# A change to a kernel

A Trainium2 kernel in raw Bass. Each change is traced through the code before it is run; then its result is given, and at the end why.

## The inputs

The reference program's inputs, by name, type and shape:

~~~text
x: float32 [4, 1024, 256]
ctx_1024: float32 [4, 77, 256]
mask_BxS2_ik1: int32 [4, 77]
g_xattn: float32 [2]
g_ffn: float32 [2]
L0_ffn_gate_w: float32 [8, 256]
L0_ffn_gate_b: float32 [8]
L0_ffn_w1: float32 [8, 256, 256]
L0_ffn_b1: float32 [8, 256]
L0_ffn_w3: float32 [8, 256, 256]
L0_ffn_b3: float32 [8, 256]
L0_ffn_w2: float32 [8, 256, 256]
L0_ffn_b2: float32 [8, 256]
L0_ffn_ws1: float32 [512, 256]
L0_ffn_bs1: float32 [512]
L0_ffn_ws3: float32 [512, 256]
L0_ffn_bs3: float32 [512]
L0_ffn_ws2: float32 [256, 512]
L0_ffn_bs2: float32 [256]
L1_xattn_Wq: float32 [256, 16]
L1_xattn_bq: float32 [16]
L1_xattn_Wk: float32 [256, 16]
L1_xattn_bk: float32 [16]
L1_xattn_Wv: float32 [256, 16]
L1_xattn_bv: float32 [16]
L1_xattn_Wo: float32 [256, 256]
L1_xattn_bo: float32 [256]
L1_ffn_w_gate: int32 [768, 256]
L1_ffn_w_up: int32 [768, 256]
L1_ffn_w_down: int32 [256, 768]
~~~

## The kernel

This version passes the check below. Parts that the changes do not touch are left out, as marked.

~~~python
from contextlib import ExitStack
import concourse.bass as bass
from concourse import mybir
B, S, D, KV = 4, 1024, 256, 77
NE, F = 8, 256
SF, LF = 512, 768
DH, NH = 16, 16
P = 128
KD = D // P
T = B * S
GT = 4
NG = T // (P * GT)
# ... lines 13 to 20 left out
P2 = 2 * P
# ... lines 22 to 26 left out
NL = HALVED // GB
EPS = 1e-5
NEG = -1e30
# ... lines 30 to 35 stand in the diff
F32 = mybir.dt.float32
F32R = mybir.dt.float32r
BF16 = mybir.dt.bfloat16
F16 = mybir.dt.float16
I32 = mybir.dt.int32
U32 = mybir.dt.uint32
def flamingo_kernel(nc, i, out):
    ctx = ExitStack()
    with ctx:
        sems = {}
        def sem(name):
            if name not in sems:
                sems[name] = ctx.enter_context(nc.semaphore(name))
            return sems[name]
        start = (nc.sbuf_base + 31) // 32 * 32
        class Area:
            def __init__(self, at, end):
                self.at, self.end = at, end
            def put(self, name, shape, dt):
                n = 1
                for s in shape[1:]:
                    n *= s
                size = (n * (2 if dt in (BF16, F16) else 4) + 31) // 32 * 32
                t = nc.alloc_sbuf_tensor_at(name, shape, dt, offset=self.at).ap()
                self.at += size
                assert self.at <= self.end, (name, self.at, self.end)
                return t
            def put_turned(self, name, shape):
                at = self.at
                plain = self.put(name, shape, F32)
                return plain, Area(at, self.at).put(f"{name}r", shape, F32R)
        top = nc.sbuf_usable_end // 32 * 32
        keep = Area(start, top)
# ... lines 69 to 84 left out
        halfpow = keep.put("halfpow", [P, 8], F32)
        row_of = keep.put("row_of", [3, 3], F32)
        expert_no = keep.put("expert_no", [P, NE], F32)
        expert_row = keep.put("expert_row", [P, NE], F32)
        tile_no = keep.put("tile_no", [NE, NP], F32)
# ... lines 90 to 96 stand in the diff
        cnt_i = keep.put("cnt_i", [NE, 3], I32)
        cnt_f = keep.put("cnt_f", [NE, 2], F32)
        pairs_to = keep.put("pairs_to", [NE, 2], F32)
# ... lines 100 to 108 left out
        padpos = keep.put("padpos", [1, NE], I32)
        rank_base = keep.put("rank_base", [P, NE], BF16)
        pos_all = keep.put("pos_all", [P, NG, 2, GT], F32)
        expert_all = keep.put("expert_all", [P, NG, 2, GT], F32)
        out_row = keep.put("out_row", [P, NG, 2, GT], U32)
        row_shift = keep.put("row_shift", [P, NE], F32)
# ... lines 115 to 125 stand in the diff
        area_s = wa.at
        wsh = wa.put("wsh", [P, 6, 512], F32R)
        wsl = wa.put("wsl", [P, 6, 512], F32R)
        area_b = wa.at
        w1 = Area(area_b, top)
        xin, xinr = zip(*(w1.put_turned(f"xin{p}", [P, GT, D]) for p in range(2)))
        ctxC = w1.put("ctxC", [P, KD, B, KV], F32)
        mean_of = w1.put("mean_of", [P, P], F32)
# ... lines 134 to 170 left out
        w0 = Area(area_b2, top)
# ... lines 172 to 176 left out
        maski = w0.put("maski", [1, B * KV], I32)
        ints = w0.put("ints", [P, P], I32)
        gains_raw = w0.put("gains_raw", [P, 4], F32)
        assert w0.at <= w1.at
        cb = Area(area_b, area_b2)
        b13 = cb.put("b13", [P, NE, 2 * F], F32)
        b2 = cb.put("b2", [P, NE, D], F32)
        c2 = Area(area_b2, top)
        wint = c2.put("wint", [P, 9, 512], F16)
        m4Th = [c2.put(f"m4Th{c}", [P, KD, GT * P], F16) for c in range(GB)]
        m4Tl = [c2.put(f"m4Tl{c}", [P, KD, GT * P], F16) for c in range(GB)]
        cx = Area(area_x, area_y)
        yg = [cx.put(f"yg{p}", [P, 2, D], F32) for p in range(3)]
# ... lines 190 to 197 stand in the diff
        area_c = c2.at
        c2.at = area_c + 8192
        area_e = c2.at
        lnT = [[c2.put(f"lnT0{q}", [P, KD, GT * P], F32R) for q in "hl"]]
        c1 = Area(area_c, area_e)
# ... lines 203 to 205 left out
        w13_size, w2_size = KD * 2 * F * 4, KD * D * 4
        ck = Area(area_a + 6 * w13_size, area_a + NE * w13_size)
# ... lines 208 to 216 left out
        ck2 = Area(area_a + 2 * NE * w13_size + 6 * w2_size, area_a + 2 * NE * w13_size + NE * w2_size)
        wo = ck2.put("wo", [P, KD, D], F32)
        b13r = ck2.put("b13r", [NE, 2 * F], F32)
# ... lines 220 to 254 left out
        bank = ctx.enter_context(nc.psum_tensor("bank", [P, 8, 512], F32))
        xs = nc.dram_tensor("rows_by_expert", [ROWS, D], F32, kind="Internal").ap()
        ys = nc.dram_tensor("expert_out", [NT * P, D], F32, kind="Internal").ap()
        xmid = nc.dram_tensor("x_shared", [T, D], F32, kind="Internal").ap()
# ... lines 259 to 263 left out
        late_rows = nc.dram_tensor("late_rows", [NL, 2, P, KD * GT * P], F32, kind="Internal").ap()
# ... lines 265 to 283 left out
            b = 6 if f == NG else full_pair(f, 2)
            return bank[:, b + h, :].rearrange("p (j d) -> p j d", j=2)
        def last_pair(n, m):
# ... lines 287 to 292 stand in the diff
            return KINDS[u] == "P"
        def tile_slot(u):
            n = KINDS[:u].count(KINDS[u])
            return n if pair(u) else NP + n
# ... lines 297 to 311 left out
        def _(sp):
            def small(dst, src, name="small_in"):
                sp.dma_start(dst, src).then_inc(sem(name), 16)
# ... lines 315 to 318 left out
            def load_expert(e):
                c = e % 3
                sp.wait_ge(sem(f"low_done{c}"), e // 3 + 2)
                src = i["wexp"][bass.ds(e * (3 * P) + 2 * P, P), :]
                sp.dma_start(stage[c], src).then_inc(sem(f"stage_in{c}"), 16)
# ... lines 324 to 327 left out
            def store_late(f):
# ... lines 329 to 331 left out
                for q, part in enumerate((n2Th, n2Tl)):
                    dst = late_rows[f // GB, q].rearrange("p (k n) -> p k n", k=KD)[:, :, here]
                    sp.dma_start(dst, part[:, :, half].bitcast(F32)).then_inc(sem("n2T_out"), 16)
# ... lines 335 to 348 left out
            small(maski, i["mask"].rearrange("b s -> (b s)").unsqueeze(0), "mask_in")
# ... lines 350 to 357 left out
            for dst, src in ((wk.rearrange("p k j -> p (k j)"), "wk"), (wv.rearrange("p k j -> p (k j)"), "wv"),
                             (wqT, "wqT"), (wo.rearrange("p k j -> p (k j)"), "wo"), (bqk, "bqk"), (bvr, "bv")):
                small(dst, i[src], "l1_in")
            small(b13r, i["b13"], "l1_in")
# ... lines 362 to 364 left out
            def step(g, p, load=True):
                if g - 1 < HALVED:
                    store_late(g - 1)
                if g + 1 < NG:
# ... lines 369 to 374 stand in the diff
            load_expert(1)
            step(1, 1)
            sp.wait_ge(sem("filled"), 3)
            small(vo0[96:97, :, :], i["bo"].unsqueeze(1).broadcast_to([1, B, D]), "bo_in")
            for g in range(2, NG):
                step(g, g % 2, load=(g + 2 < NG))
                if g < 6:
                    spare = xs[SPARE + (g - 2) * 2 * P:SPARE + (g - 1) * 2 * P, :].rearrange("(a p) d -> p a d", p=P)
                    small(spare, zeros.unsqueeze(1).broadcast_to([P, 2, D]), "spare_out")
                if g == 5:
                    sp.wait_ge(sem("setup_copied"), 7)
# ... lines 386 to 391 left out
            for e in range(NE):
                row = sp.value_load(padpos[0:1, e:e + 1], min_val=0, max_val=SPARE - P)
                sp.dma_start(xs[bass.ds(row, P), :], zeros).then_inc(sem("pad_out"), 16)
            def rows_of_unit(t, u, which):
                n, at = P2 if pair(u) else P, tile_slot(u)
# ... lines 397 to 402 left out
            def load_tile(u):
                src = rows_of_unit(xs, u, 0)
                if u >= 4:
                    sp.wait_ge(sem("tx_done"), u - 3)
                sp.dma_start(tile_of(xg[u % 4], u), src).then_inc(sem(f"tile_in{u % 4}"), 16)
            def load_weights(u):
                at, c = tile_slot(u), u % 3
                e = sp.value_load(tile_expert[0:1, at:at + 1], min_val=0, max_val=NE - 1)
                src = i["wexp"][bass.ds(e * (3 * P), 2 * P), :].rearrange("(k p) n -> p k n", k=KD)
                if u >= 3:
                    sp.wait_ge(sem("low_done0"), EARLY[0] + u - 2)
                sp.dma_start(wraw[c], src).then_inc(sem(f"stage_in{c}"), 16)
            def store_tile(u):
                dst = rows_of_unit(ys, u, 1)
                sp.wait_ge(sem("y_sum_done"), u + 1)
                sp.dma_start(dst, tile_of(yg[u % 3], u)).then_inc(sem(f"tile_out{u % 3}"), 16)
            sp.wait_ge(sem("l1_out"), 64)
            sp.wait_ge(sem("table_done"), 1)
            load_weights(0)
            sp.wait_ge(sem("table_done"), 3)
# ... lines 423 to 465 left out
            def load_a(b):
                if b >= 3:
                    sp.wait_ge(sem("out_done"), 4 * (b - 2))
                src = xmid[b * S:(b + 1) * S, :].rearrange("(c p j) d -> p c j d", c=GB, p=P)
                sp.dma_start(xa[b % 3], src).then_inc(sem(f"xa_in{b % 2}"), 16)
# ... lines 471 to 494 left out
        def _(pool):
            def chained(ins):
                pool_count[0] += 1
                ins.then_inc(sem("pool_const"), 1)
                pool.wait_ge(sem("pool_const"), pool_count[0])
# ... lines 500 to 519 left out
            def rstd_first(g):
# ... lines 521 to 523 left out
                pool.tensor_scalar(ve[0], mv[0][:, :, 1], EPS, None, ALU.add).then_inc(sem("var0"), 1)
# ... lines 525 to 528 left out
                pool.tensor_tensor(rstd1[g % 2], ve[0], halfpow[:, 0:GT], ALU.pow).then_inc(sem("rstd0"), 1)
            def rstd_second(g):
# ... lines 531 to 533 left out
                pool.tensor_tensor(rstd2, ve[1], halfpow[:, 0:GT], ALU.pow).then_inc(sem("rstd1"), 1)
# ... lines 535 to 537 left out
            def rstd_half(h):
                n = slice(2 * h, 2 * h + 2)
                pool.wait_ge(sem("var1"), 2 * h + 1)
                pool.tensor_tensor(rstd2[:, n], ve[1][:, n], halfpow[:, n], ALU.pow).then_inc(sem("rstd1"), 1)
# ... lines 542 to 544 left out
            def shared_low(c, n):
                pool.wait_ge(sem(f"high_done{c % 3}"), n)
                pool.tensor_tensor(wsl[:, c, :], stage[c % 3], wsh[:, c, :], ALU.subtract).then_inc(sem(f"low_done{c % 3}"), 1)
            def scatter(f, p, ks=(0, 1), tiles=range(GT)):
                pool.wait_ge(sem("pos_done"), f + 1)
                for k in ks:
                    for j in tiles:
                        pool.indirect_dma_start(
                            out=xs, out_offset=bass.IndirectOffsetOnAxis(ap=pos[p][:, k, j:j + 1], axis=0),
                            in_=n2[p][:, j, :], in_offset=None).then_inc(sem(f"scattered{p}"), 16)
            def step(g, p, more=True):
# ... lines 556 to 558 left out
                scatter(f, 1 - p, (0,), first)
                scatter(f, 1 - p, (0,), second)
                if more:
# ... lines 562 to 567 stand in the diff
            rstd_half(0)
            rstd_first(1)
            shared_low(4, 2)
# ... lines 571 to 637 left out
            def rstd3(which, u, used):
# ... lines 639 to 641 left out
                pool.tensor_scalar(ve3[which][:, r_], mv3[which][:, r_, 1], EPS, scaled, ALU.add, ALU.mult).then_inc(sem(f"var{which}"), 1)
# ... lines 643 to 710 left out
            rstd3(0, 6, "n3_done")
            rstd3(0, 7, "n3_done")
            rstd3(1, 6, "n4_done")
# ... lines 714 to 721 stand in the diff
            def expert_high(g):
                if g >= 6:
                    act.wait_ge(sem("setup_copied"), 8)
                    act.wait_ge(sem("l1_out"), 64)
                stage_high(g % 3, w2h[:, g, :], g // 3 + 3)
            def ln2_apply(g, p, tiles=range(GT)):
# ... lines 728 to 730 left out
                for j in tiles:
                    act.activation(n2[p][:, j, :], x1[p][:, j, :], ACT.Identity, bias=nb2[:, j:j + 1],
                                   scale=rstd2[:, j:j + 1]).then_inc(sem("n2_done"), 1)
            def t1_copy(g, banks=(4, 5), ks=range(KD)):
                act.wait_ge(sem("s_done"), halves(g - 1))
                for k in ks:
                    act.wait_ge(sem("t1_done"), KD * g + k + 1)
                    copy(n1T[:, k, :], bank[:, banks[k], :]).then_inc(sem("n1T_done"), 1)
            def t1_copy_half(h):
                act.wait_ge(sem("t1_done"), h + 1)
                copy(n1T[:, :, 2 * h * P:(2 * h + 2) * P], bank[:, 4 + h, :].rearrange("p (k n) -> p k n", k=KD))\
                    .then_inc(sem("n1T_done"), 1)
            def softmax(g, tiles=range(GT)):
# ... lines 744 to 746 left out
                for j in tiles:
                    act.activation(probs[:, j, :], bank[:, 6, j * P:j * P + KV], ACT.Exp, bias=negmax[:, j:j + 1],
                                   scale=rstd1[g % 2][:, j:j + 1], accum_out=psums[:, j:j + 1]).then_inc(sem("probs_done"), 1)
            def softmax_half(h):
                act.wait_ge(sem("negmax_done"), 2 * h + 2)
                for j in range(2 * h, 2 * h + 2):
                    act.activation(probs[:, j, :], bank[:, 6 - 4 * h, (j % 2) * P:(j % 2) * P + KV], ACT.Exp,
                                   bias=negmax[:, j:j + 1], scale=rstd1[0][:, j:j + 1],
                                   accum_out=psums[:, j:j + 1]).then_inc(sem("probs_done"), 1)
            def pt_copy(g):
                act.wait_ge(sem("pv_done"), GT * g)
                act.wait_ge(sem("pt_done"), halves(g))
                copy(probsT, bank[0:KV, 7, :]).then_inc(sem("probsT_done"), 1)
            def pt_copy_half(h):
                act.wait_ge(sem("pt_done"), h + 1)
                copy(probsT[:, 2 * h * P:(2 * h + 2) * P], bank[0:KV, 2 if h else 7, 0:2 * P]).then_inc(sem("probsT_done"), 1)
# ... lines 763 to 769 left out
            def hidden_high(f, m):
# ... lines 771 to 774 left out
                copy(hh[:, m, n], sil[m % 2][:, n]).then_inc(sem("hh_done"), 1)
            def t2_copy(g, ks=range(KD)):
                act.wait_ge(sem("t2_done"), halves(g))
                act.wait_ge(sem("n2T_out"), 32 * min(g, HALVED))
                for k in ks:
                    copy(n2Th[:, k, :], bank[:, 4 + k, :]).then_inc(sem("n2Th_done"), 1)
# ... lines 781 to 784 left out
            def logit_copy(f):
# ... lines 786 to 788 left out
                copy(logitT, bank[0:2 * NE, 7, :]).then_inc(sem("logitT_done"), 1)
# ... lines 790 to 792 left out
            def keys_copy():
                act.wait_ge(sem("setup_mm"), 1)
                act.activation(kT.rearrange("j b s -> j (b s)"), bank[0:DH, 2, 0:B * KV], ACT.Identity, bias=bqk[:, 1:2])\
                    .then_inc(sem("setup_copied"), 1)
                act.activation(vT.rearrange("j b s -> j (b s)"), bank[:, 7, 0:B * KV], ACT.Identity, bias=bvr)\
                    .then_inc(sem("setup_copied"), 1)
            def queries_copy():
                act.wait_ge(sem("setup_mm"), 2)
                for m in range(KD):
                    copy(kq0[:, m, :, :].rearrange("p b s -> p (b s)"), bank[:, piece_bank(2, m), 0:B * KV])\
                        .then_inc(sem("setup_copied"), 1)
                copy(kb0, bank[0:KV, piece_bank(2, 1), 400:400 + B]).then_inc(sem("setup_copied"), 1)
            def outs_copy(h):
                act.wait_ge(sem("setup_mm"), 3 + h)
                act.wait_ge(sem("filled"), 3)
                copy(vo0[0:KV, 2 * h:2 * h + 2, :].rearrange("p b d -> p (b d)"), bank[0:KV, piece_bank(3 + h, 0), :])\
# ... lines 809 to 815 stand in the diff
                silu(f, 0)
                if g > 1:
                    pt_copy(g)
# ... lines 819 to 842 left out
                t2_copy(g, (1,))
                if nxt:
                    softmax(g + 1, first)
# ... lines 846 to 851 stand in the diff
                             (bs13.rearrange("p a m -> p (a m)"), i["bs13"]), (bs2f, i["bs2"].partition_broadcast(3))):
                act.dma_start(dst, src).then_inc(sem("small_in"), 16)
            t1_copy_half(0)
# ... lines 855 to 871 left out
            ln2_apply(0, 0, range(2, GT))
            pt_copy(1)
            t2_copy_half(1)
# ... lines 875 to 885 stand in the diff
            silu(f, 1)
            hidden_high(f, 1)
            silu(f, 2)
            hidden_high(f, 2)
# ... lines 890 to 910 stand in the diff
                    act.wait_ge(sem("hb_done"), tile_slot(u) - NP + 1)
                    act.activation(hb[u % 2][:, 0:F], hb[u % 2][:, 0:F], ACT.Silu).then_inc(sem("silu2_done"), 1)
            def high_of(u):
                if u >= 2:
# ... lines 915 to 921 stand in the diff
            def out_copy(u):
                n = D * (2 if pair(u) else 1)
# ... lines 924 to 926 left out
                copy(yg[u % 3].rearrange("p j d -> p (j d)")[:, 0:n], bank[:, 6 + u % 2, 0:n]).then_inc(sem("y_done"), 1)
            act.wait_ge(sem("table_done"), 3)
# ... lines 929 to 944 left out
            def norm(which, u, src, dst, done, tiles):
                act.wait_ge(sem(f"shift{which}"), which * (NG + 1) + u + 1)
                for j in tiles:
                    m = u % GB * GT + j
                    act.activation(dst[:, j, :], src[:, j, :], ACT.Identity, bias=nb3[which][:, m:m + 1],
                                   scale=rs3[which][:, m:m + 1]).then_inc(sem(done), 1)
# ... lines 951 to 958 left out
            def copy_n3(u, ks=range(KD)):
                if u >= GB:
                    act.wait_ge(sem("s3_done"), u - 1)
                for k in ks:
                    act.wait_ge(sem("t3_done"), KD * u + k + 1)
                    copy(n3T[:, k, u % GB, :], bank[:, 4 + 2 * (u % GB) + k, :]).then_inc(sem("n3T_done"), 1)
            def softmax3(b):
# ... lines 966 to 970 left out
                for c in range(GB):
                    act.activation(attnT[0:KV, c, :], bank[0:KV, 4 + c, :], ACT.Exp, scale=0.25, bias=sbias[:, 1:2],
                                   accum_out=ssum2[:, c:c + 1]).then_inc(sem("attn_done"), 1)
            def copy_n4(u, ks=range(KD)):
# ... lines 975 to 979 left out
                for k in ks:
                    copy(m4Th[u % GB][:, k, :], bank[:, 6 - 2 * (u % GB) + k, :]).then_inc(sem("n4Th_done"), 1)
            def silu3(b, c, m):
# ... lines 983 to 988 left out
                act.activation(sl3[n % 3], bank[:, last_pair(b * GB + c, m), :], ACT.Silu, scale=DEQ / ROW_SCALE).then_inc(sem("sl3_done"), 1)
            def high3(b, c, m):
# ... lines 991 to 996 left out
                copy(g3h[:, m, :], sl3[n % 3]).then_inc(sem("g3h_done"), 1)
# ... lines 998 to 1003 left out
            def late_high(v, m):
# ... lines 1005 to 1007 left out
                copy(lhh[:, m, :], lsil[m % 2]).then_inc(sem("hh_done"), 1)
# ... lines 1009 to 1114 left out
        def _(pe):
# ... lines 1116 to 1146 left out
                    pe.wait_ge(sem("setup_copied"), 2)
# ... lines 1148 to 1150 left out
            def values(g, b, tiles=range(GT)):
                pe.wait_ge(sem("probsT_done"), halves(g))
                pe.wait_ge(sem("n2Tl_done"), KD * g if g > 1 else 1)
                for j in tiles:
                    mm(bank[:, 4 + j // 2, (j % 2) * D:(j % 2 + 1) * D], probsT[:, j * P:(j + 1) * P],
                       ctxr[:, bass.ds(b, 1), :].rearrange("s a d -> s (a d)"), start=True, stop=True).then_inc(sem("pv_done"), 1)
# ... lines 1157 to 1185 left out
            def up(f, m, between=None):
# ... lines 1187 to 1191 left out
                if m == 2 and f <= 5:
                    pe.wait_ge(sem("setup_copied"), (2, 2, 5, 6, 7, 8)[f])
# ... lines 1194 to 1272 left out
            def rank(f):
# ... lines 1274 to 1280 left out
                mm(o, onesb, rank_base.unsqueeze(1).broadcast_to([P, GT, NE]), start=False, stop=True).then_inc(sem("rank_done"), 1)
# ... lines 1282 to 1288 left out
            def queries():
                pe.wait_ge(sem("setup_copied"), 2)
                pe.wait_ge(sem("shared_done"), pairs(2))
                for m in range(KD):
                    mm(bank[:, piece_bank(2, m), 0:B * KV], wqT[:, m * P:(m + 1) * P], kT.rearrange("j b s -> j (b s)"), start=True, stop=True)
                for b in range(B):
                    last = mm(bank[0:KV, piece_bank(2, 1), 400 + b:401 + b], kT[:, b, :], bqk[:, 0:1], start=True, stop=True)
                last.then_inc(sem("setup_mm"), 1)
            def outs(h):
                pe.wait_ge(sem("bias_ready"), 3)
                pe.wait_ge(sem("shared_done"), pairs(3 + h))
                for b in (2 * h, 2 * h + 1):
                    o = bank[0:KV, piece_bank(3 + h, 0), (b % 2) * D:(b % 2 + 1) * D]
                    last = mm(o, vT[:, b, :], wo[:, 0, :], start=True, stop=True)
                last.then_inc(sem("setup_mm"), 1)
# ... lines 1304 to 1309 stand in the diff
            def step(g, b, bn, p, nxt=True):
                f = g - 1
                up(f, 0)
# ... lines 1313 to 1466 left out
                    pe.wait_ge(sem("xTl_done"), u - 1)
# ... lines 1468 to 1478 left out
                pe.wait_ge(sem("low_done0"), EARLY[0] + u + 1)
                pe.wait_ge(sem("xTl_done"), u + 1)
# ... lines 1481 to 1483 left out
                    pe.wait_ge(sem("hb_done"), tile_slot(u - 2) - NP + 1)
# ... lines 1485 to 1508 left out
                pe.wait_ge(sem("hTl_done"), u + 1)
# ... lines 1510 to 1518 left out
            pe.wait_ge(sem("table_done"), 3)
            experts = {0: expert_of(0)}
# ... lines 1521 to 1539 left out
                    pe.wait_ge(sem("hTl_done"), NU)
                    pe.wait_ge(sem("hb_done"), NS)
# ... lines 1542 to 1556 left out
                    pe.wait_ge(sem("xTl_done"), NU)
# ... lines 1558 to 1711 left out
        def _(dve):
            tt, ts, stt, cp = dve.tensor_tensor, dve.tensor_scalar, dve.scalar_tensor_tensor, dve.tensor_copy
            count = [0]
            def chained(ins):
                count[0] += 1
                ins.then_inc(sem("dve_const"), 1)
                dve.wait_ge(sem("dve_const"), count[0])
# ... lines 1719 to 1776 left out
            def residual_half(h):
                dve.wait_ge(sem("pscale_done"), 2 * h + 2)
                dve.wait_ge(sem("pv_done"), 2 * h + 2)
                for j in range(2 * h, 2 * h + 2):
                    stt(x1[0][:, j, :], bank[:, 4 + h, (j % 2) * D:(j % 2 + 1) * D], pscale[:, j:j + 1], xin[0][:, j, :],
                        ALU.mult, ALU.add).then_inc(sem("x1_done"), 1)
            def ln2_stats_half(h):
# ... lines 1784 to 1792 left out
                ts(ve[1][:, n], mv[1][:, n, 1], EPS, None, ALU.add).then_inc(sem("var1"), 1)
                ts(negm[:, n], mv[1][:, n, 0], -1.0, None, ALU.mult).then_inc(sem("var1"), 1)
# ... lines 1795 to 1799 left out
            def residual1(g, p, turns, tiles=range(GT)):
# ... lines 1801 to 1803 left out
                for j in tiles:
                    dve.wait_ge(sem("pv_done"), GT * g + (j // 2 + 1) * 2)
                    stt(x1[p][:, j, :], bank[:, 4 + j // 2, (j % 2) * D:(j % 2 + 1) * D], pscale[:, j:j + 1], xin[p][:, j, :],
                        ALU.mult, ALU.add).then_inc(sem("x1_done"), 1)
# ... lines 1808 to 1814 left out
            def t2_low(g, ks=range(KD)):
                for k in ks:
                    dve.wait_ge(sem("n2Th_done"), KD * g + k + 1)
                    tt(n2Tl[:, k, :], bank[:, 4 + k, :], n2Th[:, k, :], ALU.subtract).then_inc(sem("n2Tl_done"), 1)
# ... lines 1819 to 1831 left out
            def route_a(f):
                dve.wait_ge(sem("gate_done"), f + 1)
                parts = bank[:, 7, 0:2 * GT * NE].rearrange("p (j q e) -> p j q e", j=GT, q=2)
                tt(logit, parts[:, :, 1, :], gbias.unsqueeze(1).broadcast_to([P, GT, NE]), ALU.add).then_inc(sem("logit_done"), 1)
                dve.wait_ge(sem("logit_done"), 2 * f + 1)
                tt(logit, parts[:, :, 0, :], logit, ALU.add).then_inc(sem("logit_done"), 1)
# ... lines 1838 to 1843 left out
            def route_a2(f):
# ... lines 1845 to 1847 left out
                tt(dlog[:, :, NE:NE + 1], top8[:, :, 1:2], m0, ALU.subtract).then_inc(sem("dlog_done"), 1)
            def route_b(f):
                dve.wait_ge(sem("topi_done"), GT * (f + 1))
                for k in range(2):
                    tt(onehot[:, k, :, :], expert_no.unsqueeze(1).broadcast_to([P, GT, NE]),
                       top8i[:, :, k:k + 1].broadcast_to([P, GT, NE]), ALU.is_equal).then_inc(sem("onehot_done"), 1)
# ... lines 1854 to 1857 left out
                tt(routed, onehot[:, 0, :, :], onehot[:, 1, :, :], ALU.add).then_inc(sem("routed_done"), 1)
            def route_c(f):
                dve.wait_ge(sem("elog_done"), f + 1)
                dve.tensor_reduce(esum, elog[:, :, 0:NE], AX.X, ALU.add).then_inc(sem("weights_step"), 1)
                dve.wait_ge(sem("weights_step"), 4 * f + 1)
                dve.reciprocal(esum, esum).then_inc(sem("weights_step"), 1)
                dve.wait_ge(sem("weights_step"), 4 * f + 2)
                ts(gatew[:, 0, :], esum, gains[:, 2:3], None, ALU.mult).then_inc(sem("weights_step"), 1)
# ... lines 1866 to 1870 left out
            def route_d(f):
                dve.wait_ge(sem("rank_done"), f + 1)
                tt(rrow, bank[:, 7, 0:GT * NE].rearrange("p (j e) -> p j e", j=GT),
                   expert_row.unsqueeze(1).broadcast_to([P, GT, NE]), ALU.add).then_inc(sem("rrow_done"), 1)
                dve.tensor_reduce(rsum, routed.rearrange("p j e -> p e j"), AX.X, ALU.add).then_inc(sem("rsum_done"), 1)
            def route_d2(f, p, turns):
# ... lines 1877 to 1880 left out
                tt(rank_base, rank_base, rsum, ALU.add).then_inc(sem("base_done"), 1)
# ... lines 1882 to 1884 left out
                with nc.allow_low_precision(reason="sums of whole numbers below 2^24, converted at the end"):
                    dve.tensor_reduce(pos[p], rsel, AX.X, ALU.add).then_inc(sem("pos_done"), 1)
# ... lines 1887 to 1889 left out
            def step(g, p, nxt=True, more=True):
# ... lines 1891 to 1924 left out
                if g == 2:
                    dve.wait_ge(sem("l1_in"), 16 * 7)
                    tt(wo[:, 0, :], wo[:, 0, :], wo[:, 1, :], ALU.add).then_inc(sem("bias_ready"), 1)
                if g == 3:
                    chained(tt(next_less, ident[0:NE, 1:NE + 1], ident[0:NE, 0:NE], ALU.subtract))
                    chained(ts(next_less[:, NE - 1:NE], next_less[:, NE - 1:NE], -1.0, None, ALU.add))
# ... lines 1931 to 1936 stand in the diff
            chained(dve.memset(barred, 0.0))
            chained(dve.memset(row_of[:, 0:2], 0.0))
            chained(dve.memset(row_of[:, 2:3], 1.0))
# ... lines 1940 to 1943 left out
            for h in range(2):
# ... lines 1945 to 1950 left out
                if h == 0:
                    dve.wait_ge(sem("ctx_mean"), 1)
                    tt(ctxC[:, :, 0, :], ctxT[:, 0, :, :], bank[:, 6, 0:KV].unsqueeze(1).broadcast_to([P, KD, KV]), ALU.subtract)\
                        .then_inc(sem("ctx_centred"), 1)
                    dve.wait_ge(sem("mask_in"), 16)
                    ts(barred[0:1].rearrange("p b s -> p (b s)"), maski, 0.0, NEG, ALU.is_equal, ALU.mult)\
# ... lines 1957 to 1965 left out
            tt(gw[:, :, NE:2 * NE], gwf, gw[:, :, 0:NE], ALU.subtract).then_inc(sem("bias_ready"), 1)
            chained(ts(fgain, gains[:, 3:4], DEQ * DEQ / (ROW_SCALE * HID_SCALE), None, ALU.mult))
            dve.memset(rank_base, 0.0).then_inc(sem("base_done"), 1)
            def shared_bias():
# ... lines 1970 to 1975 left out
                stt(bs2[0:3, :], part[2], row_of[:, 2:3], pick, ALU.mult, ALU.add).then_inc(sem("bias_ready"), 1)
# ... lines 1977 to 1986 left out
            for k in range(KD):
                tt(ctxC[:, k, 1:B, :], ctxT[:, 1:B, k, :], bank[:, 3, 0:(B - 1) * KV].rearrange("p (b s) -> p b s", b=B - 1),
                   ALU.subtract).then_inc(sem("ctx_centred"), 1)
# ... lines 1990 to 2000 left out
            def tile_counts():
                dve.wait_ge(sem("count_mm"), 1)
                tt(padpos, bank[0:1, 7, 8:8 + NE], expert_row[0:1], ALU.add).then_inc(sem("padpos_done"), 1)
# ... lines 2004 to 2007 left out
            def tile_shift():
                dve.wait_ge(sem("tiles_done"), 1)
                ts(shift8, cnt_f[:, 0:1], -float(P), float(RC), ALU.mult, ALU.add).then_inc(sem("ge_done"), 1)
            def split_tiles():
                dve.wait_ge(sem("count_mm"), 2)
                chained(ts(pairs_to, bank[0:NE, 7, 0:2], float(NP), None, ALU.min))
                chained(ts(pair_rows, pairs_to[:, 0:1], pairs_to[:, 1:2], float(P2), ALU.subtract, ALU.mult))
                stt(rest_rows, cnt_f[:, 0:1], float(P), pair_rows, ALU.mult, ALU.subtract).then_inc(sem("tiles_done"), 1)
            def pair_steps():
                ts(ge_in[:, 0:NP], tile_no, pairs_to[:, 0:1], None, ALU.is_ge).then_inc(sem("ge_done"), 1)
                ts(pair_step, pair_rows, -1.0, float(RC), ALU.mult, ALU.add).then_inc(sem("ge_done"), 1)
                dve.wait_ge(sem("tiles_done"), 2)
                chained(tt(rest_gap, row_gap, rest_rows, ALU.subtract))
            def shift_kept():
                dve.wait_ge(sem("count_mm"), 2)
                stt(row_shift, bank[:, 6, 16:16 + NE], float(P), expert_row, ALU.mult, ALU.subtract)\
                    .then_inc(sem("row_shift_done"), 1)
            def single_steps():
                dve.wait_ge(sem("count_mm"), 3)
                cp(rest_to, bank[0:NE, 7, 40:41])
                chained(tt(rest_step[:, 0:1], bank[0:NE, 7, 41:42], rest_gap, ALU.add))
                ts(ge_in[:, NP:NU], tile_no[:, 0:NS], float(P), rest_to, ALU.mult, ALU.is_ge)
                tt(rest_step[:, 1:2], rest_step[:, 0:1], shift8, ALU.subtract).then_inc(sem("ge_done"), 1)
            def tile_tables():
                dve.wait_ge(sem("count_mm"), 4)
                ts(tile_expert, bank[0:1, 7, 64:64 + NU], float(NE - 1), None, ALU.min).then_inc(sem("table_done"), 1)
# ... lines 2034 to 2042 stand in the diff
            hidden_low(f, 0)
            split_tiles()
# ... lines 2045 to 2049 left out
            hidden(f, 2)
            hidden_low(f, 2)
            hidden(f, 3)
# ... lines 2053 to 2081 stand in the diff
                tt(hb[p][:, 0:F], hb[p][:, 0:F], hb[p][:, F:2 * F], ALU.mult).then_inc(sem("hid_done"), 1)
            def hidden_low_of(u):
# ... lines 2084 to 2090 stand in the diff
            dve.wait_ge(sem("setup_copied"), 8)
            dve.wait_ge(sem("table_done"), 3)
            rows_low(0)
# ... lines 2094 to 2113 left out
            def x2(u, ks=(0, 1), tiles=range(GT)):
# ... lines 2115 to 2120 left out
                for k in ks:
                    for j in tiles:
                        if k:
                            dve.wait_ge(sem("x2a_done"), u * GT + j + 1)
                        stt(rows_of(u)[:, j, :], yr[:, c, k, j, :], gate_all[:, u, k, j:j + 1], rows_of(u)[:, j, :],
                            ALU.mult, ALU.add).then_inc(sem("x2b_done" if k else "x2a_done"), 1)
# ... lines 2127 to 2146 left out
            def score_max(b):
# ... lines 2148 to 2155 left out
                tt(sbias[:, 0:1], smax, kbias[:, b:b + 1], ALU.add).then_inc(sem("smax_step"), 1)
                dve.wait_ge(sem("smax_step"), 5 * b + 4)
                stt(sbias[:, 1:2], kbias[:, b:b + 1], 1.0, sbias[:, 0:1], ALU.mult, ALU.subtract).then_inc(sem("smax_step"), 1)
                dve.wait_ge(sem("smax_step"), 5 * b + 5)
                ts(sbias[:, 1:2], sbias[:, 1:2], 0.25, None, ALU.mult).then_inc(sem("sbias_done"), 1)
            def scaled_values(b):
                dve.wait_ge(sem("attn_done"), GB * (b + 1))
                tt(ssum, ssum2[:, 0:1], ssum2[:, 1:2], ALU.add).then_inc(sem("vscale_step"), 1)
                dve.wait_ge(sem("vscale_step"), 3 * b + 1)
                dve.reciprocal(ssum, ssum).then_inc(sem("vscale_step"), 1)
                dve.wait_ge(sem("vscale_step"), 3 * b + 2)
                ts(vscale[0:KV, :], ssum, gains[0:KV, 1:2], None, ALU.mult).then_inc(sem("vscale_step"), 1)
# ... lines 2168 to 2170 left out
                ts(vob, vo[0:97, b, :], vscale, None, ALU.mult).then_inc(sem("vob_done"), 1)
# ... lines 2172 to 2187 left out
            def hidden3(b, c, m):
                n = (b * GB + c) * ML + m
                dve.wait_ge(sem("sl3_done"), n + 1)
                stt(sl3[n % 3], bank[:, last_pair(b * GB + c, m) + 1, :], HID_SCALE, sl3[n % 3], ALU.mult, ALU.mult).then_inc(sem("g3_done"), 1)
            def low3(b, c, m):
                n = (b * GB + c) * ML + m
                dve.wait_ge(sem("g3h_done"), n + 1)
                tt(g3l[:, m, :], sl3[n % 3], g3h[:, m, :], ALU.subtract).then_inc(sem("low3_done"), 1)
# ... lines 2196 to 2212 left out
            def late_low(v, m):
                dve.wait_ge(sem("hh_done"), MS * (NG + v) + m + 1)
                tt(lhl[:, m, :], lsil[m % 2], lhh[:, m, :], ALU.subtract).then_inc(sem("hl_done"), 1)
# ... lines 2216 to 2395 left out
def kernel(**inputs):
# ... lines 2397 to 2406 left out
    wexp = np.stack([np.stack([w13[e, :P], w13[e, P:], slices(w2[e].T)]) for e in range(NE)])
# ... lines 2408 to 2443 left out
~~~

## The check

Each version is built for the chip and then run in the instruction-level simulator with its race detector on. The run must end, and the outputs must be finite and agree with the reference within bounds. A version can fail by a data race, a semaphore race, a deadlock, NaN or inf, wrong values, a read of memory that it has not written, or a refusal by the build. The simulator fills memory that was never written with NaN and refuses most reads of bytes that still belong to an earlier tile.

## Change 1, to the kernel above

~~~diff
--- before.py
+++ after.py
@@ -30,6 +30,9 @@
 DEQ = 1.0 / 127.0
 ROW_SCALE = 2.0 ** 11
 HID_SCALE = 2.0 ** -19
+LARGEST = 2.0 ** 15 / 16
+SMALLEST = 1e-30
+EXPONENT = 0x7F800000
 ALU = mybir.AluOpType
 ACT = mybir.ActivationFunctionType
 AX = mybir.AxisListType
@@ -90,7 +93,8 @@
         base_no = keep.put("base_no", [1, NU], F32)
         next_less = keep.put("next_less", [NE, NE], F32)
         row_gap = keep.put("row_gap", [NE, 1], F32)
-        b13c = keep.put("b13c", [P, 4, NE], F32)
+        b13c = keep.put("b13c", [P, 5, NE], F32)
+        wsum = b13c[:, 4, :]
         incl = keep.put("incl", [NE, NE], F32)
         excl = keep.put("excl", [NE, NE], F32)
         zeros = keep.put("zeros", [P, D], F32)
@@ -115,11 +119,18 @@
         gate_all = keep.put("gate_all", [P, NG, 2, GT], F32)
         tile_expert = keep.put("tile_expert", [1, NU], I32)
         tile_row = keep.put("tile_row", [1, 2, NU], I32)
+        wsq = keep.put("wsq", [P, NE], F32)
+        wpow = keep.put("wpow", [P, NE], F32)
+        wpow_i = Area(keep.at - NE * 4, keep.at).put("wpow_i", [P, NE], I32)
+        wscale = keep.put("wscale", [P, NE], F32)
+        unscale = keep.put("unscale", [P, NE], F32)
+        b3c = keep.put("b3c", [P, 2, NE], F32)
         area_a = keep.at
+        early = Area(area_a, top).put("early", [P, 2, KD, 2 * F], F32)
         wa = Area(area_a, top)
         wraw = [wa.put(f"wraw{p}", [P, KD, 2 * F], F32) for p in range(3)]
-        wph = [wa.put(f"wph{p}", [P, KD, 2 * F], F32R) for p in range(2)]
-        wpl = [wa.put(f"wpl{p}", [P, KD, 2 * F], F32R) for p in range(2)]
+        wph = [wa.put(f"wph{p}", [P, KD, 2 * F], F16) for p in range(2)]
+        wpl = [wa.put(f"wpl{p}", [P, KD, 2 * F], F16) for p in range(2)]
         wa.at = area_a + 2 * NE * KD * 2 * F * 4
         w2h = wa.put("w2h", [P, NE, KD * D], F32R)
         w2l = wa.put("w2l", [P, NE, KD * D], F32R)
@@ -190,8 +201,8 @@
         ct = Area(area_a + 8 * KD * 2 * F * 4, area_a + (2 * NE - 1) * KD * 2 * F * 4)
         xgr = [ct.put(f"xg{p}", [P, 2, D], F32R) for p in range(4)]
         xg = [t.bitcast(F32) for t in xgr]
-        xTh = [ct.put(f"xTh{p}", [P, KD * P2], F32R) for p in range(2)]
-        xTl = [ct.put(f"xTl{p}", [P, KD * P2], F32R) for p in range(2)]
+        xTh = [ct.put(f"xTh{p}", [P, KD * P2], F16) for p in range(2)]
+        xTl = [ct.put(f"xTl{p}", [P, KD * P2], F16) for p in range(2)]
         hb, hbr = zip(*(ct.put_turned(f"hb{p}", [P, 2 * F]) for p in range(2)))
         hTh = [ct.put(f"hTh{p}", [P, KD * P2], F32R) for p in range(2)]
         hTl = [ct.put(f"hTl{p}", [P, KD * P2], F32R) for p in range(2)]
@@ -287,6 +298,8 @@
             return 2 * ((n + m) % 2)
         def piece_bank(f, n):
             return (2 * (f % 2) + 2 + n) % 4
+        def early_of(g):
+            return range(g - 1, g) if g < 3 else range(2 * g - 4, 2 * g - 2) if g < 6 else range(0)
         def halves(g):
             return g + 2
         def pair(u):
@@ -369,6 +382,11 @@
                     load_expert(g + 1)
                 if load:
                     load_x(g + 2, p)
+                for at, e in enumerate(early_of(g)):
+                    if early_of(g)[0]:
+                        sp.wait_ge(sem("norm_step"), early_of(g)[0])
+                    src = i["wexp"][e * (3 * P):e * (3 * P) + 2 * P, :].rearrange("(k p) n -> p k n", k=KD)
+                    sp.dma_start(early[:, at], src).then_inc(sem("early_in"), 16)
                 store_mid(g - 1, 1 - p)
             load_x(2, 0)
             load_expert(0)
@@ -562,6 +580,11 @@
                     rstd_first(g + 2)
                 scatter(f, 1 - p, (1,), first)
                 scatter(f, 1 - p, (1,), second)
+                if g == 6:
+                    pool.wait_ge(sem("setup_copied"), 8)
+                    pool.tensor_scalar(wpow, wsum, SMALLEST, None, ALU.max).then_inc(sem("norm_step"), 1)
+                    pool.wait_ge(sem("norm_step"), NE + 1)
+                    pool.tensor_tensor(wpow, wpow, halfpow[:, 0:NE], ALU.pow).then_inc(sem("norm_step"), 1)
             rstd_first(0)
             shared_low(0, 1)
             shared_low(1, 1)
@@ -714,8 +737,8 @@
             rstd3(1, 7, "n4_done")
         @block.scalar
         def _(act):
-            def copy(dst, src):
-                return act.activation(dst, src, ACT.Copy)
+            def copy(dst, src, scale=1.0):
+                return act.activation(dst, src, ACT.Copy, scale=scale)
             def stage_high(c, dst, n):
                 act.wait_ge(sem(f"stage_in{c}"), 16 * n)
                 copy(dst, stage[c]).then_inc(sem(f"high_done{c}"), 1)
@@ -809,7 +832,7 @@
                     .then_inc(sem("setup_copied"), 1)
             def biases_copy():
                 act.wait_ge(sem("setup_mm"), 5)
-                copy(b13c.rearrange("p m e -> p (m e)"), bank[:, piece_bank(5, 0), 0:4 * NE]).then_inc(sem("setup_copied"), 1)
+                copy(b13c.rearrange("p m e -> p (m e)"), bank[:, piece_bank(5, 0), 0:5 * NE]).then_inc(sem("setup_copied"), 1)
             def step(g, p, nxt=True):
                 f = g - 1
                 first, second = range(2), range(2, GT)
@@ -846,6 +869,10 @@
                 if nxt:
                     softmax(g + 1, second)
                 expert_high(g)
+                for at, e in enumerate(early_of(g)):
+                    act.wait_ge(sem("early_in"), 16 * (early_of(g)[-1] + 1))
+                    w = early[:, at].rearrange("p k n -> p (k n)")
+                    act.activation(w, w, ACT.Square, accum_out=wsq[:, e:e + 1]).then_inc(sem("norm_step"), 1)
             for dst, src in ((gains_raw[:, 0:2], i["g_xattn"].partition_broadcast(P)),
                              (gains_raw[:, 2:4], i["g_ffn"].partition_broadcast(P)),
                              (gbias, i["gate_b"].partition_broadcast(P)), (gwf.rearrange("p k e -> p (k e)"), i["gate_w"]),
@@ -875,11 +902,16 @@
             for g in range(1, NG):
                 step(g, g % 2, nxt=(g + 1 < NG))
             f = NG - 1
+            experts = {}
+            def scale_of(table, e):
+                return table[:, bass.ds(e, 1)]
             def weights_high(u):
+                at = tile_slot(u)
+                experts[u] = act.value_load(tile_expert[0:1, at:at + 1], min_val=0, max_val=NE - 1)
                 act.wait_ge(sem(f"stage_in{u % 3}"), 16 * (EARLY[u % 3] + u // 3 + 1))
                 if u >= 2:
                     act.wait_ge(sem("hm_done"), u - 1)
-                copy(wph[u % 2], wraw[u % 3]).then_inc(sem("high_done0"), 1)
+                copy(wph[u % 2], wraw[u % 3], scale_of(wscale, experts[u])).then_inc(sem("high_done0"), 1)
             logit_copy(f)
             silu(f, 0)
             hidden_high(f, 0)
@@ -890,21 +922,22 @@
             silu(f, 3)
             route_exp(f)
             hidden_high(f, 3)
+            act.wait_ge(sem("table_done"), 1)
+            act.wait_ge(sem("norm_step"), NE + 4)
             weights_high(0)
             def rows_high(u):
                 n = KD * (P2 if pair(u) else P)
                 act.wait_ge(sem("tx_done"), u + 1)
-                copy(xTh[u % 2][:, 0:n], bank[:, 4 + u % 2, 0:n]).then_inc(sem("xTh_done"), 1)
+                copy(xTh[u % 2][:, 0:n], bank[:, 4 + u % 2, 0:n], ROW_SCALE).then_inc(sem("xTh_done"), 1)
             def silu_of(u):
                 if pair(u):
-                    at = tile_slot(u)
-                    e = act.value_load(tile_expert[0:1, at:at + 1], min_val=0, max_val=NE - 1)
+                    at, e = tile_slot(u), experts[u]
                     act.wait_ge(sem("ha_done"), at + 1)
                     if u >= 2:
                         act.wait_ge(sem("hTl_done"), u - 1)
                     for m in range(2):
                         n = slice(m * P2, (m + 1) * P2)
-                        act.activation(hb[u % 2][:, n], bank[:, 2 * (u % 2), n], ACT.Silu,
+                        act.activation(hb[u % 2][:, n], bank[:, 2 * (u % 2), n], ACT.Silu, scale=scale_of(unscale, e),
                                        bias=b13c[:, m:m + 1, bass.ds(e, 1)].rearrange("p m e -> p (m e)"))\
                             .then_inc(sem("silu2_done"), 1)
                 else:
@@ -915,7 +948,7 @@
                     act.wait_ge(sem("y_mm_done"), u - 1)
                 if pair(u):
                     act.wait_ge(sem("h2_done"), 2 * (tile_slot(u) + 1))
-                    copy(hTh[u % 2], hb[u % 2]).then_inc(sem("hTh_done"), 1)
+                    copy(hTh[u % 2], hb[u % 2], scale_of(unscale, experts[u])).then_inc(sem("hTh_done"), 1)
                 else:
                     act.wait_ge(sem("th_done"), tile_slot(u) - NP + 1)
                     copy(hTh[u % 2][:, 0:KD * P], bank[:, 6 + u % 2, KD * P:2 * KD * P]).then_inc(sem("hTh_done"), 1)
@@ -1304,6 +1337,8 @@
             def biases():
                 pe.wait_ge(sem("l1_in"), 16 * 7)
                 pe.wait_ge(sem("shared_done"), pairs(5))
+                pe.wait_ge(sem("norm_step"), NE)
+                mm(bank[:, piece_bank(5, 0), 4 * NE:5 * NE], mean_of, wsq, start=True, stop=True)
                 for m in range(4):
                     last = pe.transpose(bank[:, piece_bank(5, 0), m * NE:(m + 1) * NE], b13r[:, m * P:(m + 1) * P], ident[0:NE, 0:NE])
                 last.then_inc(sem("setup_mm"), 1)
@@ -1931,6 +1966,14 @@
                     chained(ts(row_gap, ident[0:NE, NE - 1:NE], float(NP * P2), float(RC), ALU.mult, ALU.add))
                     chained(ts(base_no[0:1, 0:NP], tile_no[0:1, :], float(P2), None, ALU.mult))
                     chained(ts(base_no[0:1, NP:NU], tile_no[0:1, 0:NS], float(P), None, ALU.mult))
+                if g == 7:
+                    dve.wait_ge(sem("norm_step"), NE + 2)
+                    chained(ts(wpow_i, wpow_i, EXPONENT, None, ALU.bitwise_and))
+                    chained(ts(wscale, wpow, LARGEST, None, ALU.mult))
+                    chained(ts(wpow, wscale, ROW_SCALE, None, ALU.mult))
+                    dve.reciprocal(unscale, wpow).then_inc(sem("norm_step"), 1)
+                    stt(b3c, b13c[:, 2:4, :], ROW_SCALE, wscale.unsqueeze(1).broadcast_to([P, 2, NE]), ALU.mult, ALU.mult)\
+                        .then_inc(sem("norm_step"), 1)
             chained(dve.memset(ones3, 0.0))
             chained(dve.memset(ones3[0:3, :], 1.0))
             chained(dve.memset(bs2, 0.0))
@@ -2034,9 +2077,15 @@
                 for q in range(2):
                     tt(tile_row[0:1, q, :], bank[0:1, 7, 128 + 64 * q:128 + 64 * q + NU], base_no, ALU.add)\
                         .then_inc(sem("table_done"), 1)
+            experts = {}
+            def scale_of(table, e):
+                return table[:, bass.ds(e, 1)]
             def weights_low(u):
+                at = tile_slot(u)
+                experts[u] = dve.value_load(tile_expert[0:1, at:at + 1], min_val=0, max_val=NE - 1)
                 dve.wait_ge(sem("high_done0"), EARLY[0] + u + 1)
-                tt(wpl[u % 2], wraw[u % 3], wph[u % 2], ALU.subtract).then_inc(sem("low_done0"), 1)
+                stt(wpl[u % 2], wraw[u % 3], scale_of(wscale, experts[u]), wph[u % 2], ALU.mult, ALU.subtract)\
+                    .then_inc(sem("low_done0"), 1)
             hidden(f, 0)
             tile_counts()
             tile_shift()
@@ -2053,29 +2102,31 @@
             hidden_low(f, 3)
             shift_kept()
             route_c(f)
+            dve.wait_ge(sem("table_done"), 1)
+            dve.wait_ge(sem("norm_step"), NE + 4)
             weights_low(0)
             shared_out(f, 1, (0,))
             shared_out(f, 1, (1,))
             def rows_low(u):
                 n = KD * (P2 if pair(u) else P)
                 dve.wait_ge(sem("xTh_done"), u + 1)
-                tt(xTl[u % 2][:, 0:n], bank[:, 4 + u % 2, 0:n], xTh[u % 2][:, 0:n], ALU.subtract).then_inc(sem("xTl_done"), 1)
+                stt(xTl[u % 2][:, 0:n], bank[:, 4 + u % 2, 0:n], ROW_SCALE, xTh[u % 2][:, 0:n], ALU.mult, ALU.subtract)\
+                    .then_inc(sem("xTl_done"), 1)
             def gated(u):
-                at, p = tile_slot(u), u % 2
-                e = dve.value_load(tile_expert[0:1, at:at + 1], min_val=0, max_val=NE - 1)
+                e, p = experts[u], u % 2
                 dve.wait_ge(sem("hm_done"), u + 1)
                 if pair(u):
                     for m in range(2):
                         n = slice(m * P2, (m + 1) * P2)
                         dve.wait_ge(sem("silu2_done"), silus(u) + m + 1)
                         stt(hb[p][:, n], bank[:, 2 * p + 1, n],
-                            b13c[:, 2 + m:3 + m, bass.ds(e, 1)].rearrange("p m e -> p (m e)"), hb[p][:, n], ALU.add, ALU.mult)\
+                            b3c[:, m:m + 1, bass.ds(e, 1)].rearrange("p m e -> p (m e)"), hb[p][:, n], ALU.add, ALU.mult)\
                             .then_inc(sem("h2_done"), 1)
                 else:
                     if u >= 2:
                         dve.wait_ge(sem("hTl_done"), u - 1)
-                    tt(hb[p], bank[:, 2 * p, :], b13[:, bass.ds(e, 1), :].rearrange("p a n -> p (a n)"), ALU.add)\
-                        .then_inc(sem("hb_done"), 1)
+                    stt(hb[p], bank[:, 2 * p, :], scale_of(unscale, e), b13[:, bass.ds(e, 1), :].rearrange("p a n -> p (a n)"),
+                        ALU.mult, ALU.add).then_inc(sem("hb_done"), 1)
             def gated_single(u):
                 p = u % 2
                 dve.wait_ge(sem("silu2_done"), silus(u) + 1)
@@ -2084,7 +2135,7 @@
                 p = u % 2
                 dve.wait_ge(sem("hTh_done"), u + 1)
                 if pair(u):
-                    tt(hTl[p], hb[p], hTh[p], ALU.subtract).then_inc(sem("hTl_done"), 1)
+                    stt(hTl[p], hb[p], scale_of(unscale, experts[u]), hTh[p], ALU.mult, ALU.subtract).then_inc(sem("hTl_done"), 1)
                 else:
                     tt(hTl[p][:, 0:KD * P], bank[:, 6 + p, KD * P:2 * KD * P], hTh[p][:, 0:KD * P], ALU.subtract)\
                         .then_inc(sem("hTl_done"), 1)
~~~

### Trace

1. Hunks in order.
 - Constants: LARGEST = 2048, SMALLEST, EXPONENT.
 - `b13c` grows to [P,5,NE]; `wsum` is its plane 4.
 - `keep`: `wsq`, `wpow`, alias `wpow_i`, `wscale`, `unscale`, `b3c`; `early` overlays area_a; `wph`/`wpl` become F16.
 - `xTh`/`xTl` become F16.
 - `early_of(g)`.
 - sp: loads into `early`, semaphore `early_in`, waits on `norm_step`.
 - Pool g == 6: max and pow on `wpow`.
 - act: `copy` takes a scale; `biases_copy` takes 40 columns; Square with `accum_out`; scaled weight, row and hidden copies; `experts` dict.
 - PE `biases`: one more matmul and a wait on `norm_step`.
 - DVE g == 7: scale tables; scaled lows; `gated`, `hidden_low_of`.

2. `early_of`, with NG = 4096/512 = 8. g=1 gives {0}, g=2 {1}, g=3 {2,3}, g=4 {4,5}, g=5 {6,7}, g=6 and 7 empty. Every expert appears once. The printed sp and act calls of `step` begin at 1, so range(-1,0) is not used.

3. Is `early` overwritten while Square still reads it? The sp waits are: g=1 none, g=2 `norm_step` 1, g=3 2, g=4 4, g=5 6. Each equals the count of all Squares issued by earlier steps, so both halves are free. act waits `early_in` at 16, 32, 64, 96, 128, which is the full total issued up to that step. Two DMAs share the semaphore at g=3 to 5; the Trainium skill's DMA page warns that a partial count tells nothing about one transfer, but each wait here needs the full sum. Closed.

4. Shapes: `early[:, at]` is [P,2,512] and the source is 256 rows × 512 columns, rearranged to p k n. This matches the `load_weights` source. `accum_out=wsq[:, e:e+1]` has the form used for `psums`, and columns 0 to 7 are all written before PE reads them.

5. `norm_step` bookkeeping: act adds 8, Pool reaches 9 then 10, DVE's reciprocal and `stt` reach 11 and 12 = NE + 4. Pool begins only after `setup_copied` 8, which needs `setup_mm` 5, which needs PE past `norm_step` 8. DVE waits NE + 2 = 10. Every level has a single possible source, so no semaphore race is seen. `setup_copied` reaches 8 as 2 + 3 + 2 + 1.

6. Can the waits form a cycle? sp step g blocks on Squares at the end of act step g-1. Before that, sp step g has issued `store_late(g-1)` and `load_expert(g+1)`. act step g-1 needs `n2T_out` 32*(g-1) at most, whose stores stand at the head of sp step g-1, ahead of the blocked point. The x tile for g was loaded in sp step g-2, or, for g = 2, by `load_x(2, 0)` ahead of the steps. PE `biases` precedes the f = 5 use guarded by `(2, 2, 5, 6, 7, 8)[f]`, and act's Squares of experts 6 and 7 end act step 5. The exact call place of `biases` is left out. act waits `setup_copied` 8 in `expert_high(6)`, so its own `biases_copy` is issued by then. Pool's wait stands last in its step 6. No printed line makes a circle.

7. PSUM in `biases`: bank piece_bank(5,0) = 0. The matmul fills columns 32:40, then transposes fill 0:32. A later start flag clears bits over the bank, not data, by the Trainium skill's PSUM page, so the means survive. The increment on the last transpose covers the first matmul, as PE matmuls complete in order. `mean_of` and `wsq` are both F32. `mean_of` lies at area_b + 10656, under the later `b13`; `b13` also covers `xin`, still wanted by the last group, and its load is left out.

8. DVE g == 7: the `chained` calls wait after each op: and, wscale, wpow, then `unscale`. `b3c` reads `b13c[:, 2:4]` and `wscale`, the latter complete by its chained wait. `wpow_i` is 32 bytes starting at keep.at - 32, exactly `wpow`. Masking keeps a power of two. The bitwise immediate on I32 is legal raw bits.

9. Does F16 overflow? If `mean_of` holds 1/256 (its fill is left out), wsum = Σw²/256, so |w| ≤ 16·sqrt(wsum), and 2048 × rsqrt × that ≤ 2^15, under 65504. Rows are normalised, at most about 16, and ×2048 gives 32768. The low halves keep the residual near 22 bits in total.

10. Algebra: a pair bank holds 2048·wscale·(x·w). Silu uses scale = unscale plus the raw bias. The gate side adds `b3c` = bias·2048·wscale, so hb is scaled by 1/unscale; `hTh` copies with unscale and `hTl` subtracts from hb·unscale. Singles multiply the bank by unscale and add b13 before Silu, and their later copies stay unscaled. Both halves agree.

11. Who writes `experts[u]`? `weights_high(u)` and `weights_low(u)`, for all u, ahead of `silu_of` and `gated` of that u in data order. act reads `tile_expert` after `table_done` 1. On DVE, is `tile_tables()` called before the new wait? It must come before the old `table_done` 3 wait; lines between `hidden(f, 2)` and that wait show no call except possibly in left-out gaps, and five left-out lines follow `split_tiles()`, where the hidden(f,1) work and three table steps fit. No later gap lies before the wait. Closed.

12. Does `load_weights(0)` overwrite `early` too soon? `wraw[0]` and `wraw[1]` are its two halves. sp waits `table_done` 1, from DVE after g == 7, which follows `norm_step` 10, which follows all Squares. Ordered. Whether another early tenant sits in area_a to area_a + 8192 is left out; `ck` starts at +24576 and `ct` at +32768.

13. Operands: `stt` for `xTl` has one PSUM input. Matmul operands `xTh` and `wph` change to F16 together with their lows. A [P,1] scale on ACTIVATE is allowed by the Trainium skill's ScalarE page; for Copy in particular it does not say. Register-offset scalars were already used for `b13c`. The `keep` growth is 224 bytes against an unseen slack.

14. No fault follows from the printed lines. The riskiest new access is `early` over the `wraw` slots; the `norm_step` waits and `sp.wait_ge(sem("table_done"), 1)` close it. Residual risk lies in the unseen area_a tenants and the builder's view of a pointer scale on Copy. A pass is forecast.

Verdict before the run: it passes the check (chance of passing: 78 in 100).

### Result

The version read memory that it had not written, or went out of bounds.

~~~text
RuntimeError: Attempt to read data for sbuf tensor wpow_i_98 (id: 55) accessed memory that's potentially conflicting with
  - wpow_97 (line 62, 
~~~

## Trying a fix

The message, cut after "line 62,", refuses a read through `wpow_i_98` because its bytes potentially conflict with `wpow_97`. `Area(keep.at - NE * 4, keep.at).put("wpow_i", ...)` allocates a second tensor on exactly the 32 bytes of `wpow`. Pool's max and pow write those bytes as `wpow`; DVE then waits for `norm_step` NE + 2 and reads them as `wpow_i` in the `bitwise_and`. The order is sound, but the bytes still belong to `wpow`. Letting only that read pass would not do, since the result would be written as `wpow_i` and read by `ts(wscale, wpow, ...)`. A repair must give one tensor two dtypes, as `t.bitcast(F32)` does for `xg`. The declaration mends every use. `early` also overlays `wraw`, but each is filled by its own DMA before it is read.

~~~diff
--- before.py
+++ after.py
@@ -122,5 +122,5 @@
         wsq = keep.put("wsq", [P, NE], F32)
         wpow = keep.put("wpow", [P, NE], F32)
-        wpow_i = Area(keep.at - NE * 4, keep.at).put("wpow_i", [P, NE], I32)
+        wpow_i = wpow.bitcast(I32)
         wscale = keep.put("wscale", [P, NE], F32)
         unscale = keep.put("unscale", [P, NE], F32)
~~~

Pool's writes, the mask in place and the reads for `wscale` now all name the tensor `wpow`, so no second owner of those bytes exists. The view keeps the shape [P, NE] and the address, the space total is unchanged, and the `norm_step` and `chained` waits still order the accesses. What remains is what the refusal hid: the integer immediate `EXPONENT`, the scales taken at a register offset, and the F16 halves. These look sound but had not all been exercised. Chance of passing: 85 in 100.

The patched version passed the check.

The run confirms that one tensor viewed by `wpow.bitcast(I32)` satisfies the check, and that the immediate, the register-offset scales and the F16 halves named as risks pass in the simulator; the patched version was not run on a chip. The patch only quiets the check: address, mask and waits stay as they were, so the program does the same work. It gives up no overlap and no part of the change. The view could also stand at the two operands of the `bitwise_and`.

## Why change 1 failed

The deciding rule is ownership by name: most reads through one tensor are refused while the bytes belong to another, whatever the semaphores order. It comes from the message and from the check's statement about bytes that still belong to an earlier tile. Before the change neither tensor existed, and the change of dtype of `xg` went through a view of the tensor itself. `put_turned` also puts a second tensor, F32R over F32, on the same bytes in the version that passes; the lines that read `xinr` and `hbr` are left out, so what is printed does not show why the check accepts those.

On a chip the alias would do no harm by the code: the semaphore orders the accesses, and the Trainium skill's page on DVE operands says that bit-vector mode passes raw bits and that AND is exact there. Not run there.

The trace in hindsight. Step 8 went wrong. It says "`wpow_i` is 32 bytes starting at keep.at - 32, exactly `wpow`" and then checks only the mask and the immediate. It took equal addresses as enough and never asked who writes under the name `wpow_i` before the first read, although the first instruction that names it has it as source as well as destination. The idiom the patched version uses was printed twice, in `xg` and in `store_late`.

Step 14's "No fault follows from the printed lines" is therefore false. It named `early` as the riskiest access, but in the printed lines `early` and `wraw` are each read only after a DMA into that name.

Step 5 gives the order of `norm_step` over act, Pool and DVE and holds; that order is what would make the read sound on a chip. Step 11 places the call of `tile_tables()` in omitted lines by elimination, and the passing run of the patched version shows that the wait is met.

To carry over. When a change allocates a second named tensor over live bytes to change dtype, check for each read, under the new name or the old, that the latest write of those bytes went through the same name; ordering and equal addresses did not satisfy this simulator here, while a bitcast of the written tensor did.
